# A change to a kernel

A Trainium2 kernel in Tile for eight cores. Each change is traced through the code before it is run; then its result is given, and at the end why.

## The inputs

From the reference program:

~~~python
kernel_name = 'mk_decoder_preln_d1_seqx_r4_0f9587'
~~~

The reference program's inputs, by name, type and shape, before any split over the cores:

~~~text
x: bfloat16 [4, 512, 512]
ctx_512: bfloat16 [4, 512, 128]
L0_attn_wq_w: bfloat16 [512, 512]
L0_attn_wq_b: bfloat16 [512]
L0_attn_wk_w: bfloat16 [512, 128]
L0_attn_wk_b: bfloat16 [128]
L0_attn_wv_w: bfloat16 [512, 128]
L0_attn_wv_b: bfloat16 [128]
L0_attn_o_w: bfloat16 [512, 512]
L0_attn_o_b: bfloat16 [512]
L0_xattn_W: bfloat16 [1, 256]
L0_xattn_b: bfloat16 [1]
L0_ffn_gate_w: bfloat16 [8, 512]
L0_ffn_w1: bfloat16 [8, 512, 704]
L0_ffn_w2: bfloat16 [8, 352, 512]
L0_ffn_sw1: bfloat16 [352, 512]
L0_ffn_sw2: bfloat16 [352, 512]
L0_ffn_sw3: bfloat16 [512, 352]
~~~

## The kernel

This version passes the check below.

~~~python
import numpy as np
from concourse import bass, mybir
from concourse.libnrt import PhysicalAddress, get_dma_mask_from_physical, logical_to_physical_core_id
BF = mybir.dt.bfloat16
F32 = mybir.dt.float32
AF = mybir.ActivationFunctionType
OP = mybir.AluOpType
ET = mybir.EngineType
NP_BF = mybir.dt.np(BF)
D = 512
T = 512
I = 352
E = 8
CH = ((0, 128), (128, 128), (256, 96))
EPS = 1e-5
def input_shard_spec():
    return {
        "x": (("core_a", "core_b"), None, None),
        "ctx_512": (("core_a", "core_b"), None, None),
    }
def _tables():
    half = 16
    inv = 1.0 / 10000.0 ** (np.arange(half, dtype=np.float32) / half)
    ang = np.arange(T, dtype=np.float32)[:, None] * inv[None, :]
    cos = np.tile(np.cos(ang), (1, 2)).astype(np.float32)
    sin = np.tile(np.sin(ang), (1, 2)).astype(np.float32)
    sin = sin * np.where(np.arange(32) < 16, -1.0, 1.0).astype(np.float32)[None, :]
    cs = np.concatenate([cos, sin], axis=1)
    kt = cs.reshape(4, 128, 64).transpose(1, 0, 2).reshape(128, 256)
    ident = np.eye(128, dtype=np.float32)
    per_half = []
    for h in range(2):
        own = cs.reshape(4, 2, 64, 64)[:, h]
        qt = own.reshape(2, 2, 64, 64).transpose(1, 2, 0, 3).reshape(128, 128)
        mask = np.where(np.arange(128)[:, None] <= (h * 64 + np.arange(64))[None, :], 0.0, -30000.0).astype(np.float32)
        per_half.append(np.concatenate([ident, kt, qt, mask], axis=1))
    return np.stack(per_half).astype(NP_BF)
class Clock:
    def __init__(self):
        self.free = {"pe": 1.9, "act": 1.6, "dve": 1.3, "pool": 0.6, "dma": 0.0, "sp": 0.3}
        self.w = {}
        self.r = {}
        self.rd = {}
        self.psum = set()
        self.held = set()
        self.prev = {}
        self.tags = {}
        self.cols = {}
    def key(self, ap):
        return ap.tensor.name
    def alloc(self, pool_name, bufs, tag, ap):
        lst = self.tags.setdefault((pool_name, tag), [])
        k = self.key(ap)
        if pool_name.startswith("ps"):
            self.psum.add(k)
        if len(lst) >= bufs:
            self.prev[k] = lst[-bufs]
        lst.append(k)
    def slot_free(self, pool_name, bufs, tag):
        lst = self.tags.get((pool_name, tag), [])
        if len(lst) >= bufs and lst[-bufs] in self.held:
            return 1.0e6
        return self.touched(lst[-bufs]) + 0.15 if len(lst) >= bufs else 0.0
    def hold(self, ap):
        self.held.add(self.key(ap))
    def drop(self, ap):
        self.held.discard(self.key(ap))
    def touched(self, k):
        return max(self.w.get(k, (0.0, ""))[0], self.r.get(k, 0.0))
    def avail(self, ap, eng="pe"):
        t, e = self.w.get(self.key(ap), (0.0, eng))
        if e == eng:
            return t + (0.12 if eng == "dve" else 0.0)
        return t + 0.19
    def op(self, eng, dur, reads, writes, cols=0.0):
        st = self.free[eng]
        for ap in reads:
            st = max(st, self.avail(ap, eng))
            k = self.key(ap)
            if k in self.psum and self.rd.get(k, eng) != eng:
                st = max(st, self.r.get(k, 0.0) + 0.15)
        for ap in writes:
            k = self.key(ap)
            st = max(st, self.r.get(k, 0.0))
            if k in self.prev:
                st = max(st, self.touched(self.prev.pop(k)) + 0.15)
        if eng == "pe":
            tick = int((st + 8.6) / 3.4133)
            if self.cols.get(tick - 1, 0) < 3060:
                dur *= 1.62
            self.cols[tick] = self.cols.get(tick, 0) + cols
        end = st + dur
        self.free[eng] = end
        for ap in reads:
            k = self.key(ap)
            self.r[k] = max(self.r.get(k, 0.0), end)
            self.rd[k] = eng
        for ap in writes:
            self.w[self.key(ap)] = (max(end, self.w.get(self.key(ap), (0.0, ""))[0]), eng)
        return end
def _n(ap):
    n = 1
    for d in ap.shape[1:]:
        n *= d
    return n
class Eng:
    def __init__(self, clock, name, real):
        self._c, self._name, self._real = clock, name, real
    def __getattr__(self, fn):
        real = getattr(self._real, fn)
        c, eng = self._c, self._name
        def call(*args, **kw):
            aps = {}
            if args:
                aps["out"] = args[0]
                for i, a_ in enumerate(args[1:]):
                    if hasattr(a_, "tensor"):
                        aps[i] = a_
            aps.update({k: v for k, v in kw.items() if hasattr(v, "tensor")})
            out = aps.pop("out")
            n = _n(out)
            writes = [out] + ([aps.pop("accum_out")] if "accum_out" in aps else [])
            reads = list(aps.values())
            wide = any(str(v.dtype).endswith("float32") for v in reads + [out] if _n(v) > 8)
            cols = 0.0
            if eng == "pe":
                dur = n / 1950.0
                cols = n * reads[-1].shape[0] / 128.0
                if n in (132, 256) and len(out.shape) == 3:
                    dur *= 1.8
            elif eng == "act":
                dur = 0.055 + n * 0.83e-3
            elif fn == "bn_stats":
                dur = 0.6
            elif eng == "dve":
                dur = 0.07 + n * (1.03e-3 if wide else 0.5e-3)
            elif fn == "memset":
                dur = 0.05 + n * 0.8e-3
            elif fn == "tensor_scalar":
                dur = 0.06 + n * 1.0e-3
            else:
                dur = 0.06 + n * 2.2e-3 if n > 4 else 0.5
            c.op(eng, dur, reads, writes, cols)
            return real(*args, **kw)
        return call
class Pool_:
    def __init__(self, clock, name, bufs, real):
        self.c, self.name, self.bufs, self.real = clock, name, bufs, real
    def tile(self, shape, dt, name, tag=None):
        kw = {} if tag is None else {"tag": tag}
        ap = self.real.tile(shape, dt, name=name, **kw)
        self.c.alloc(self.name, self.bufs, tag or name, ap)
        return ap
class Order:
    def __init__(self, clock, filler):
        self.c = clock
        self.streams = []
        self.filler = filler
        self.now = 0.0
    def add(self, gen):
        s = [gen, []]
        self.streams.append(s)
        self.step(s)
        return s
    def step(self, s):
        try:
            s[1] = next(s[0]) or []
        except StopIteration:
            self.streams.remove(s)
    def ready(self, s):
        t = 0.0
        gate = 0.0
        for x in s[1]:
            if isinstance(x, str):
                if x != "np":
                    gate = self.c.free[x] - 0.1
            elif callable(x):
                t = max(t, x())
            elif isinstance(x, tuple):
                t = max(t, x[0].c.slot_free(x[0].name, x[0].bufs, x[1]))
            else:
                t = max(t, self.c.avail(x))
        return max(t, min(gate, t + 0.6))
    def run(self, until=None):
        while self.streams:
            if until is not None and until():
                return
            now = self.now = max(self.now, self.c.free["pe"])
            r = [(self.ready(s), s) for s in self.streams]
            go = [s for t, s in r if t <= now + 0.04]
            pick = next((s for s in go if any(isinstance(x, str) for x in s[1])), go[0] if go else None)
            if pick is None:
                t, pick = min(r, key=lambda v: v[0])
                if self.filler is not None and t - now > 0.3:
                    self.filler(t - 0.15)
                self.now = max(now, t)
            self.step(pick)
def kernel(tc, ins, outs):
    nc = tc.nc
    with tc.manual_schedule(engines={ET.PE, ET.Activation, ET.DVE, ET.Pool}):
        _body(tc, nc, ins, outs[0])
def _body(tc, nc, ins, out):
    x, ctx = ins["x"], ins["ctx_512"]
    half_d = nc.inline_tensor(_tables(), name="half_tab")
    half_sp = nc.sync.partition_id() % 2
    half_dv = nc.vector.partition_id() % 2
    ck = Clock()
    pe, act, dve, gp = (Eng(ck, n, r) for n, r in (("pe", nc.tensor), ("act", nc.scalar), ("dve", nc.vector), ("pool", nc.gpsimd)))
    with (
        tc.sbuf_pool(name="sb", bufs=1) as sb,
        tc.sbuf_pool(name="wk", bufs=2) as wk_,
        tc.sbuf_pool(name="wa", bufs=8) as wa_,
        tc.psum_pool(name="psS", bufs=2) as psS_,
        tc.psum_pool(name="psM", bufs=2) as psM_,
        tc.psum_pool(name="psG", bufs=2) as psG_,
        tc.psum_pool(name="psY", bufs=1) as psY_,
    ):
        wk, wa = Pool_(ck, "wk", 2, wk_), Pool_(ck, "wa", 8, wa_)
        psS, psM, psG = Pool_(ck, "psS", 2, psS_), Pool_(ck, "psM", 2, psM_), Pool_(ck, "psG", 2, psG_)
        psY = Pool_(ck, "psY", 1, psY_)
        Y0_, Y1_ = (psY, "yp0"), (psY, "yp1")
        S_, M_, G_ = (psS, "S"), (psM, "misc"), (psG, "gu")
        def bank(name, slot=M_, dt=F32, shape=None):
            return slot[0].tile(shape or [128, 512], dt, name=name, tag=slot[1])
        def row(ap):
            return ap.rearrange("(o f) -> o f", o=1)
        def ld(q, out, in_, slow=1.0):
            eng = {"sp": nc.sync, "act": nc.scalar, "pool": nc.gpsimd}[q]
            eng.dma_start(out=out, in_=in_)
            cost = 0.5 if q == "pool" else 0.36
            qq = "pool" if q == "pool" else "sp"
            ck.free[qq] += cost
            size = 1
            for d in out.shape:
                size *= d
            st = max(ck.free["dma"], ck.free[qq] + 1.0)
            ck.free["dma"] = st + size * 2 / 330e3 * slow
            k = ck.key(out)
            ck.w[k] = (max(ck.w.get(k, (0.0, ""))[0], ck.free["dma"] + 0.9), "dma")
        xs = [sb.tile([128, D], BF, name=f"xs{j}", tag=f"xs{j}") for j in range(4)]
        ld("sp", xs[0][:], x[0, 0:128, :])
        ld("act", xs[1][:], x[0, 128:256, :])
        htab = sb.tile([128, 128 + 256 + 128 + 64], BF, name="htab")
        ld("sp", htab[:], half_d[bass.ds(half_sp, 1), :, :].rearrange("o p f -> (o p) f"))
        ident = htab[:, 0:128]
        ktab = htab[:, 128:384].rearrange("p (j s d) -> p j s d", j=4, s=2)
        qtab = htab[:, 384:512].rearrange("p (t s d) -> p t s d", t=2, s=2)
        mask = htab[:, 512:576]
        wkv = sb.tile([128, 4, 256], BF, name="wkv")
        ld("act", wkv[:, :, 0:128], ins["L0_attn_wk_w"].rearrange("(k p) f -> p k f", p=128), 2.0)
        ld("sp", wkv[:, :, 128:256], ins["L0_attn_wv_w"].rearrange("(k p) f -> p k f", p=128), 2.0)
        brow = sb.tile([1, 768], BF, name="brow")
        orow = sb.tile([1, 512], BF, name="orow")
        wx = sb.tile([128, 2], BF, name="wx")
        xb = sb.tile([128, 1], BF, name="xb")
        ld("pool", brow[:, 512:640], row(ins["L0_attn_wk_b"]))
        ld("pool", brow[:, 640:768], row(ins["L0_attn_wv_b"]))
        ld("pool", brow[:, 0:512], row(ins["L0_attn_wq_b"]))
        ld("pool", orow[:], row(ins["L0_attn_o_b"]))
        ld("pool", wx[:], ins["L0_xattn_W"].rearrange("o (c p) -> p (o c)", p=128))
        ld("pool", xb[:], row(ins["L0_xattn_b"]).broadcast_to([128, 1]))
        wq_s = sb.tile([128, 4, D], BF, name="wq_s")
        ld("act", wq_s[:], ins["L0_attn_wq_w"].rearrange("(k p) f -> p k f", p=128))
        for j in range(2, 4):
            ld("sp", xs[j][:], x[0, j * 128:(j + 1) * 128, :])
        ctxs = sb.tile([128, 4, 128], BF, name="ctxs")
        ld("sp", ctxs[:], ctx[0].rearrange("(j p) d -> p j d", p=128), 2.0)
        xo = sb.tile([128, 2, D], BF, name="xo")
        xr = x.rearrange("o (j hh r) f -> (o j) hh r f", hh=2, r=64)
        for t in range(2):
            for jj in range(2):
                ld("sp", xo[jj * 64:(jj + 1) * 64, t, :], xr[2 * t + jj, bass.ds(half_sp, 1), :, :].rearrange("o r f -> (o r) f"))
        gate = sb.tile([8, D], BF, name="gate")
        ld("sp", gate[:], ins["L0_ffn_gate_w"][:, :])
        wo_s = sb.tile([128, 4, D], BF, name="wo_s")
        ld("sp", wo_s[:], ins["L0_attn_o_w"].rearrange("(k p) f -> p k f", p=128))
        sw_raw = [sb.tile([128, 3, D], BF, name=f"sw_raw{w}") for w in range(2)]
        for w, nm in enumerate(("L0_ffn_sw1", "L0_ffn_sw2")):
            ld("sp", sw_raw[w][:, 0:2, :], ins[nm][0:256, :].rearrange("(k p) f -> p k f", p=128))
            ld("sp", sw_raw[w][0:96, 2, :], ins[nm][256:352, :])
        sw3_raw = sb.tile([128, 4, I], BF, name="sw3_raw")
        ld("sp", sw3_raw[:], ins["L0_ffn_sw3"].rearrange("(k p) f -> p k f", p=128))
        w1 = []
        w2 = []
        for e in range(E):
            w1.append(sb.tile([128, 4, 2 * I], BF, name=f"w1_{e}"))
            w2.append(sb.tile([128, 3, D], BF, name=f"w2_{e}"))
            ld("sp", w1[e][:], ins["L0_ffn_w1"][e].rearrange("(k p) f -> p k f", p=128))
            ld("sp", w2[e][:, 0:2, :], ins["L0_ffn_w2"][e, 0:256, :].rearrange("(k p) f -> p k f", p=128))
            ld("sp", w2[e][0:96, 2, :], ins["L0_ffn_w2"][e, 256:352, :])
        warm = sb.tile([128, 256], BF, name="warm")
        nc.vector.memset(warm[:], 0.25)
        ones = sb.tile([1, 128], BF, name="ones")
        nc.vector.memset(ones[:], 1.0)
        mhalf = sb.tile([128, 2], F32, name="mhalf")
        nc.vector.memset(mhalf[:], -0.5)
        vaug = [sb.tile([128, 2, 4, 33], BF, name=f"vaug{t}") for t in range(2)]
        actw = sb.tile([128, 1], F32, name="actw")
        nc.scalar.activation(out=actw[:], in_=mhalf[:, 0:1], func=AF.Exp)
        cwb = [sb.tile([128, E + 1, 128], BF, name=f"cwb{t}") for t in range(2)]
        krz = sb.tile([128, 2, 640], BF, name="krz")
        P = [[sb.tile([128, 2 * t + 2, 4, 128], BF, name=f"P{t}{b}") for b in range(2)] for t in range(2)]
        every = [sb.tile([128, 8, D], BF, name=f"every{t}") for t in range(2)]
        sink = psY.tile([128, D], F32, name="sink", tag="yp1")
        for t in range(2):
            nc.vector.memset(vaug[t][:], 1.0)
        for t in range(2):
            for b in range(2):
                nc.vector.memset(P[t][b][:, 2 * t + 1, :, 0:64], 0.0)
        nc.gpsimd.memset(krz[:].rearrange("p a b -> p (a b)").bitcast(F32), 0.0)
        ck.free["pool"] = 4.3
        for t in range(2):
            nc.vector.memset(cwb[t][:, 0, :], 0.5)
        ck.free["dve"] = 3.3
        ck.free["act"] = 3.1
        def dummies(until):
            while ck.free["pe"] < until and ck.cols.get(int((ck.free["pe"] + 8.6) / 3.4133), 0) < 3200:
                pe.matmul(sink[:, 0:256], warm[:, 0:128], warm[:, 0:256], start=True, stop=True)
        def evac(out, in_):
            n = _n(out)
            ta = max(ck.free["act"], ck.avail(in_, "act")) + n * 0.83e-3
            td = max(ck.free["dve"], ck.avail(in_, "dve")) + n * 0.55e-3
            if ta < td:
                act.copy(out=out, in_=in_)
            else:
                dve.tensor_copy(out=out, in_=in_)
        DV_, AC_, NP_ = "dve", "act", "np"
        def later(d):
            at = max(order.now, ck.free["pe"]) + d
            return lambda: at
        def rstd_of(var_ap, dst, n):
            ve = wk.tile([128, n], F32, name="ve")
            dve.tensor_scalar(out=ve[:], in0=var_ap, scalar1=EPS, scalar2=None, op0=OP.add)
            gp.tensor_tensor(out=dst, in0=ve[:], in1=mhalf[:, 0:n], op=OP.pow)
        xnT = [sb.tile([128, 4, 128], BF, name=f"xnT{j}") for j in range(4)]
        xown = [sb.tile([128, 4, 128], BF, name=f"xown{t}") for t in range(2)]
        kT = [sb.tile([128, 2, 4, 128], BF, name=f"kT{t}") for t in range(2)]
        qT = [sb.tile([128, 4, 128], BF, name=f"qT{t}") for t in range(2)]
        def stage_qkv(t):
            Q_ = (M_, G_)[t]
            st = sb.tile([128, 2, 6], F32, name=f"st{t}")
            mv = sb.tile([128, 2, 2], F32, name=f"mv{t}")
            xns = []
            if t == 0:
                rs = []
                for jj in range(2):
                    yield [xs[jj], DV_]
                    dve.bn_stats(out=st[:, jj, :], in_=xs[jj][:])
                    dve.bn_aggr(out=mv[:, jj, :], in_=st[:, jj, :])
                    rs.append(wk.tile([128, 1], F32, name=f"rs{jj}"))
                    rstd_of(mv[:, jj, 1:2], rs[jj][:], 1)
                for jj in range(2):
                    yield [rs[jj], DV_]
                    xn = sb.tile([128, D], BF, name=f"xn{jj}")
                    dve.tensor_scalar(out=xn[:], in0=xs[jj][:], scalar1=mv[:, jj, 0:1], scalar2=rs[jj][:],
                                      op0=OP.subtract, op1=OP.mult)
                    xns.append(xn)
            else:
                sm, nm, ss, ve, rr = (sb.tile([128, 2], F32, name=f"ln1_{q}") for q in range(5))
                for jj in range(2):
                    yield [xs[2 + jj], AC_]
                    xn = sb.tile([128, D], BF, name=f"xn{2 + jj}")
                    act.activation(out=xn[:], in_=xs[2 + jj][:], func=AF.Identity, accum_out=sm[:, jj:jj + 1])
                    xns.append(xn)
                yield [sm, NP_]
                gp.tensor_scalar(out=nm[:], in0=sm[:], scalar1=-1.0 / D, scalar2=None, op0=OP.mult)
                for jj in range(2):
                    yield [nm, AC_]
                    act.activation(out=xns[jj][:], in_=xs[2 + jj][:], func=AF.Square, bias=nm[:, jj:jj + 1], accum_out=ss[:, jj:jj + 1])
                yield [ss, NP_]
                gp.tensor_scalar(out=ve[:], in0=ss[:], scalar1=1.0 / D, scalar2=EPS, op0=OP.mult, op1=OP.add)
                gp.tensor_tensor(out=rr[:], in0=ve[:], in1=mhalf[:], op=OP.pow)
                for jj in range(2):
                    yield [rr, NP_]
                    gp.tensor_scalar(out=xns[jj][:], in0=xs[2 + jj][:], scalar1=nm[:, jj:jj + 1], scalar2=rr[:, jj:jj + 1], op0=OP.add, op1=OP.mult)
            for jj in range(2):
                yield [xns[jj], htab, Q_]
                tp = bank("tp", Q_, BF, [128, 4, 128])
                for k in range(4):
                    pe.transpose(tp[:, k, :], xns[jj][:, k * 128:(k + 1) * 128], ident)
                evac(xnT[2 * t + jj][:], tp[:])
                yield [xnT[2 * t + jj], DV_]
                dve.tensor_copy(out=xown[t][:, :, jj * 64:(jj + 1) * 64],
                                in_=xnT[2 * t + jj][:].rearrange("p k (h r) -> p k h r", h=2)[:, :, bass.ds(half_dv, 1), :].rearrange("p k h r -> p k (h r)"))
            yield [wkv, brow, Q_]
            kvp = bank("kvp", Q_)
            ck.hold(kvp)
            for jj in range(2):
                yield [xnT[2 * t + jj]]
                for k in range(4):
                    pe.matmul(kvp[:, jj * 256:(jj + 1) * 256], xnT[2 * t + jj][:, k, :], wkv[:, k, :], start=(k == 0), stop=False)
                pe.matmul(kvp[:, jj * 256:(jj + 1) * 256], ones[:], brow[:, 512:768], start=False, stop=True)
            qc = wk.tile([128, 16, 32], BF, name="qc")
            qs = wk.tile([128, 16, 32], BF, name="qs")
            qr = wk.tile([128, 4, 4, 32], BF, name="qr")
            kc = wk.tile([128, 2, 4, 32], BF, name="kc")
            ks = wk.tile([128, 2, 4, 32], BF, name="ks")
            kr = krz
            kr_d = kr[:].rearrange("p j (g r) -> p j g r", g=4)[:, :, :, 0:32]
            def q_proj():
                yield [xown[t], wq_s, Q_]
                qp = bank("qp", Q_)
                ck.hold(qp)
                for k in range(4):
                    if k == 2:
                        yield []
                    pe.matmul(qp[:], xown[t][:, k, :], wq_s[:, k, :], start=(k == 0), stop=False)
                pe.matmul(qp[:], ones[:], brow[:, 0:512], start=False, stop=True)
                return qp
            kt_ = ktab[:, 2 * t:2 * t + 2]
            ke = (dve, gp)[t]
            kvin = kvp
            if t == 1:
                kvin = sb.tile([128, D], BF, name="kv_sb", tag="xs1")
                yield [kvp, AC_]
                act.copy(out=kvin[:], in_=kvp[:])
                ck.drop(kvp)
            kv4 = kvin[:].rearrange("p (j s f) -> p j s f", j=2, s=2)
            kin = kv4[:, :, 0, :].rearrange("p j (g d) -> p j g d", g=4)
            if t == 0:
                qp = yield from q_proj()
            yield [kvin, (DV_, NP_)[t]]
            ke.tensor_tensor(out=kc[:], in0=kin, in1=kt_[:, :, 0:1, :].broadcast_to([128, 2, 4, 32]), op=OP.mult)
            for s_ in range(2):
                ke.tensor_tensor(out=ks[:, :, :, s_ * 16:(s_ + 1) * 16], in0=kin[:, :, :, (1 - s_) * 16:(2 - s_) * 16],
                                 in1=kt_[:, :, 1:2, s_ * 16:(s_ + 1) * 16].broadcast_to([128, 2, 4, 16]), op=OP.mult)
            ke.tensor_tensor(out=kr_d, in0=kc[:], in1=ks[:], op=OP.add)
            va = dict(out=vaug[t][:, :, :, 0:32], in_=kv4[:, :, 1, :].rearrange("p j (g d) -> p j g d", g=4))
            if t == 0:
                act.copy(**va)
                ck.drop(kvp)
            else:
                gp.tensor_copy(**va)
                qp = yield from q_proj()
            qin = qp
            if t == 1:
                qin = sb.tile([128, D], BF, name="q_sb", tag="xs0")
                yield [qp, AC_]
                act.copy(out=qin[:], in_=qp[:])
                ck.drop(qp)
            src = qin[:].rearrange("p (h d) -> p h d", h=16)
            yield [qin, DV_]
            dve.tensor_tensor(out=qc[:], in0=src, in1=qtab[:, t, 0:1, :].broadcast_to([128, 16, 32]), op=OP.mult)
            yield [kr, Q_]
            tk = bank("tk", Q_, BF, [128, 2, 4, 128])
            for jj in range(2):
                for g in range(4):
                    pe.transpose(tk[:, jj, g, :], kr[:, jj, g * 128:(g + 1) * 128], ident)
            act.copy(out=kT[t][:], in_=tk[:])
            for s_ in range(2):
                yield [DV_]
                dve.tensor_tensor(out=qs[:, :, s_ * 16:(s_ + 1) * 16], in0=src[:, :, (1 - s_) * 16:(2 - s_) * 16],
                                  in1=qtab[:, t, 1:2, s_ * 16:(s_ + 1) * 16].broadcast_to([128, 16, 16]), op=OP.mult)
            ck.drop(qp)
            yield [DV_]
            dve.tensor_tensor(out=qr[:].rearrange("p c g d -> p g c d"), in0=qc[:].rearrange("p (g c) d -> p g c d", g=4),
                              in1=qs[:].rearrange("p (g c) d -> p g c d", g=4), op=OP.add)
            yield [qr, Q_]
            tq = bank("tq", Q_, BF, [128, 4, 128])
            for c in range(4):
                pe.transpose(tq[:, c, :], qr[:, c].rearrange("p g d -> p (g d)"), ident)
            evac(qT[t][:], tq[:])
        scale = 1.0 / float(np.sqrt(np.float32(32)))
        attn = [sb.tile([128, D], BF, name=f"attn{t}") for t in range(2)]
        def stage_attn(t):
            nkb = 2 * t + 2
            mb = mask[:, None, :].broadcast_to([128, 4, 64])
            def pv_of(g):
                Pg = P[t][g % 2]
                pv = bank("pv")
                for c in range(4):
                    for kb in range(nkb):
                        pe.matmul(pv[:, c * 33:(c + 1) * 33], Pg[:, kb, c, :], vaug[kb // 2][:, kb % 2, g, :],
                                  start=(kb == 0), stop=(kb == nkb - 1))
                pv3 = pv[:, 0:132].rearrange("p (c d) -> p c d", c=4)
                rc = wk.tile([128, 4, 1], F32, name="rc")
                dve.reciprocal(out=rc[:], in_=pv3[:, :, 32:33])
                dve.tensor_tensor(out=attn[t][:, g * 128:(g + 1) * 128].rearrange("p (c d) -> p c d", c=4),
                                  in0=pv3[:, :, 0:32], in1=rc[:].broadcast_to([128, 4, 32]), op=OP.mult)
            for g in range(4):
                Pg = P[t][g % 2]
                for kb in range(nkb):
                    yield [kT[kb // 2], qT[t], S_]
                    S = psS.tile([128, 4, 128], F32, name="S", tag="S")
                    diag = kb - 2 * t
                    lo_q = 64 if diag == 1 else 0
                    pe.matmul(S[:, :, lo_q:128], kT[kb // 2][:, kb % 2, g, :], qT[t][:, :, lo_q:128], start=True, stop=(diag < 0))
                    if diag >= 0:
                        pe.matmul(S[:, :, diag * 64:diag * 64 + 64], ident, mb, start=False, stop=True)
                    act.activation(out=Pg[:, kb, :, lo_q:128], in_=S[:, :, lo_q:128], func=AF.Exp, scale=scale)
                    if kb == 1 and g > 0:
                        yield [P[t][(g - 1) % 2], M_]
                        pv_of(g - 1)
            state[f"attn{t}"] = True
            yield [P[t][1], M_]
            pv_of(3)
        t2 = [sb.tile([128, D], BF, name=f"t2_{t}") for t in range(2)]
        ctxT = sb.tile([128, 4, 2, 64], BF, name="ctxT")
        gateT = sb.tile([128, 4, 8], BF, name="gateT")
        def stage_sig():
            yield [ctxs, G_]
            tp = bank("tpc", G_, BF, [128, 4, 128])
            for j in range(4):
                pe.transpose(tp[:, j, :], ctxs[:, j, :], ident)
            act.copy(out=ctxT[:].rearrange("p j h r -> p j (h r)"), in_=tp[:])
            cto = sb.tile([128, 4, 64], BF, name="cto")
            dve.tensor_copy(out=cto[:], in_=ctxT[:, :, bass.ds(half_dv, 1), :].rearrange("p j h r -> p j (h r)"))
            yield [gate, G_]
            tg = bank("tg", G_, BF, [128, 4, 8])
            for k in range(4):
                pe.transpose(tg[:, k, :], gate[:, k * 128:(k + 1) * 128], ident[0:8, 0:8])
            act.copy(out=gateT[:], in_=tg[:])
            yield [cto, G_, wx, xb]
            si = bank("si", G_)
            for t in range(2):
                pe.matmul(si[:, t:t + 1], cto[:, 2 * t:2 * t + 2, :].rearrange("p j r -> p (j r)"), wx[:, 0:1], start=True, stop=True)
            bias = sb.tile([128, 2], F32, name="sgb")
            dve.tensor_scalar(out=bias[:], in0=si[:, 0:2], scalar1=xb[:], scalar2=0.5, op0=OP.add, op1=OP.mult)
            yield [G_]
            sj = bank("sj", G_)
            ck.hold(sj)
            pe.matmul(sj[:], wx[:, 1:2].broadcast_to([128, 128]), ctxT[:].rearrange("p j h r -> p (j h r)"), start=True, stop=True)
            for t in range(2):
                yield [bias, sj, AC_]
                act.activation(out=t2[t][:], in_=sj[:], func=AF.Tanh, bias=bias[:, t:t + 1], scale=0.5)
                gp.tensor_scalar(out=t2[t][:], in0=t2[t][:], scalar1=0.3, scalar2=0.3, op0=OP.mult, op1=OP.add)
            ck.drop(sj)
        sw1T = sb.tile([128, 4, 2 * I], BF, name="sw1T")
        sw3T = sb.tile([128, 3, D], BF, name="sw3T")
        state = {}
        def idle():
            return min(ck.free["dve"], ck.free["act"]) - 0.2
        def stage_shared_w():
            for w in range(2):
                for i, (o, n) in enumerate(CH):
                    yield [sw_raw[w], Y0_, idle]
                    tp = bank("tps", Y0_, BF, [128, 4, 128])
                    for k in range(4):
                        pe.transpose(tp[:, k, 0:n], sw_raw[w][0:n, i, k * 128:(k + 1) * 128], ident[0:n, 0:n])
                    evac(sw1T[:, :, w * I + o:w * I + o + n], tp[:, :, 0:n])
            for i, (o, n) in enumerate(CH):
                yield [sw3_raw, Y0_, idle]
                tp = bank("tps3", Y0_, BF, [128, 4, 128])
                for k in range(4):
                    pe.transpose(tp[0:n, k, :], sw3_raw[:, k, o:o + n], ident)
                evac(sw3T[0:n, i, :].rearrange("p (k h) -> p k h", k=4), tp[0:n])
            state["shared"] = True
        x2 = [sb.tile([128, D], F32, name=f"x2_{t}") for t in range(2)]
        cc2 = [sb.tile([128, 1], F32, name=f"cc2_{t}") for t in range(2)]
        hT = [sb.tile([128, 4, 128], BF, name=f"hT{t}") for t in range(2)]
        def stage_mid(t):
            yield [xo, M_, orow]
            op = bank("op")
            ck.hold(op)
            pe.matmul(op[:], ident, xo[:, t, :], start=True, stop=False)
            pe.matmul(op[:], ones[:], orow[:], start=False, stop=False)
            yield [attn[t], M_]
            tp = bank("tpa", M_, BF, [128, 4, 128])
            for k in range(4):
                pe.transpose(tp[:, k, :], attn[t][:, k * 128:(k + 1) * 128], ident)
            aT = wk.tile([128, 4, 128], BF, name="aT")
            evac(aT[:], tp[:])
            yield [aT, wo_s]
            for k in range(4):
                pe.matmul(op[:], aT[:, k, :], wo_s[:, k, :], start=False, stop=(k == 3))
            x1 = op
            yield [op, DV_]
            st = wk.tile([128, 6], F32, name="st2")
            mv = wk.tile([128, 2], F32, name="mv2")
            r = wk.tile([128, 1], F32, name="r2")
            dve.bn_stats(out=st[:], in_=x1[:])
            dve.bn_aggr(out=mv[:], in_=st[:])
            rstd_of(mv[:, 1:2], r[:], 1)
            yield [r, t2[t], DV_]
            a = wk.tile([128, 1], F32, name="a2")
            dve.tensor_scalar(out=a[:], in0=r[:], scalar1=0.4, scalar2=1.0, op0=OP.mult, op1=OP.add)
            dve.scalar_tensor_tensor(out=x2[t][:], in0=x1[:], scalar=a[:], in1=t2[t][:], op0=OP.mult, op1=OP.add)
            ck.drop(op)
            st3 = wk.tile([128, 6], F32, name="st3")
            mv3 = wk.tile([128, 2], F32, name="mv3")
            r3 = wk.tile([128, 1], F32, name="r3")
            dve.bn_stats(out=st3[:], in_=x2[t][:])
            dve.bn_aggr(out=mv3[:], in_=st3[:])
            rstd_of(mv3[:, 1:2], r3[:], 1)
            dve.tensor_scalar(out=cc2[t][:], in0=r[:], scalar1=mv[:, 0:1], scalar2=-0.4, op0=OP.mult, op1=OP.mult)
            yield [r3, DV_]
            hi = wk.tile([128, D], BF, name="hi")
            dve.tensor_scalar(out=hi[:], in0=x2[t][:], scalar1=mv3[:, 0:1], scalar2=r3[:], op0=OP.subtract, op1=OP.mult)
            yield [hi, M_]
            tph = bank("tph", M_, BF, [128, 4, 128])
            for k in range(4):
                pe.transpose(tph[:, k, :], hi[:, k * 128:(k + 1) * 128], ident)
            evac(hT[t][:], tph[:])
            state[f"h{t}"] = True
            lo = wk.tile([128, D], BF, name="lo")
            xf = wk.tile([128, D], F32, name="xf")
            yield [DV_]
            dve.tensor_scalar(out=xf[:], in0=x2[t][:], scalar1=mv3[:, 0:1], scalar2=r3[:], op0=OP.subtract, op1=OP.mult)
            yield [DV_]
            dve.tensor_tensor(out=lo[:], in0=xf[:], in1=hi[:], op=OP.subtract)
            yield [lo, M_]
            tpl = bank("tpl", M_, BF, [128, 4, 128])
            for k in range(4):
                pe.transpose(tpl[:, k, :], lo[:, k * 128:(k + 1) * 128], ident)
            loT = wk.tile([128, 4, 128], BF, name="loT")
            evac(loT[:], tpl[:])
            yield [loT, hT[t], gateT, M_]
            lg = bank("lg")
            ck.hold(lg)
            for k in range(4):
                pe.matmul(lg[:, 0:8], hT[t][:, k, :], gateT[:, k, :], start=(k == 0), stop=False)
            for k in range(4):
                pe.matmul(lg[:, 0:8], loT[:, k, :], gateT[:, k, :], start=False, stop=(k == 3))
            yield [lg, DV_]
            mx = wk.tile([128, 8], F32, name="mx")
            dve.max(out=mx[:], in_=lg[:, 0:8])
            nmx = wk.tile([128, 1], F32, name="nmx")
            dve.tensor_scalar(out=nmx[:], in0=mx[:, 0:1], scalar1=-1.0, scalar2=None, op0=OP.mult)
            ex = wk.tile([128, 8], F32, name="ex")
            se = wk.tile([128, 1], F32, name="se")
            act.activation(out=ex[:], in_=lg[:, 0:8], func=AF.Exp, bias=nmx[:], scale=1.0, accum_out=se[:])
            ck.drop(lg)
            yield [se, DV_]
            rse = wk.tile([128, 1], F32, name="rse")
            dve.reciprocal(out=rse[:], in_=se[:])
            sc = wk.tile([128, 8], F32, name="sc")
            dve.tensor_scalar(out=sc[:], in0=ex[:], scalar1=rse[:], scalar2=None, op0=OP.mult)
            ms = wk.tile([128, 8], F32, name="ms")
            dve.max(out=ms[:], in_=sc[:])
            den = wk.tile([128, 1], F32, name="den")
            dve.tensor_scalar(out=den[:], in0=ms[:, 0:1], scalar1=ms[:, 1:2], scalar2=1e-20, op0=OP.add, op1=OP.add)
            dve.reciprocal(out=den[:], in_=den[:])
            mk = wk.tile([128, 8], F32, name="mk")
            dve.tensor_scalar(out=mk[:], in0=sc[:], scalar1=ms[:, 1:2], scalar2=den[:], op0=OP.is_ge, op1=OP.mult)
            cw = wk.tile([128, 8], BF, name="cw")
            dve.scalar_tensor_tensor(out=cw[:], in0=sc[:], scalar=0.5, in1=mk[:], op0=OP.mult, op1=OP.mult)
            for hf in range(2):
                yield [cw, M_]
                cb = bank("cb")
                for e in range(4):
                    pe.matmul(cb[:, e * 128:(e + 1) * 128], cw[:, hf * 4 + e:hf * 4 + e + 1].broadcast_to([128, 128]), ident,
                              start=True, stop=True)
                evac(cwb[t][:, hf * 4 + 1:hf * 4 + 5, :], cb[:].rearrange("p (e q) -> p e q", e=4))
            state[f"cw{t}"] = True
        def w_in(e):
            return sw1T if e == E else w1[e]
        def w_out(e):
            return sw3T if e == E else w2[e]
        oS = [sb.tile([128, D], BF, name=f"oS{t}") for t in range(2)]
        def ffn_streams(t, es):
            jobs = []
            for a in range(0, len(es), 2):
                pair = es[a:a + 2]
                for e in pair:
                    jobs.append([(e, 0), (e, 1)])
                jobs.append([(e, 2) for e in pair])
            total = sum(len(j) for j in jobs)
            filled, warmed, unscaled, ready = [], [], [], []
            live = {"up": True, "th": True}
            def scale_act(job, ac, n):
                as_ = wa.tile([128, 256], BF, name="as_")
                e, w = (job[0][0] + 1) % (E + 1), 128 * len(job)
                if all(q == E for q, _ in job):
                    gp.tensor_scalar(out=as_[0:n, 0:w], in0=ac[0:n, 0:w], scalar1=0.5, scalar2=None, op0=OP.mult)
                else:
                    if job[0][0] == job[-1][0]:
                        cb = cwb[t][0:n, e:e + 1, :].broadcast_to([n, len(job), 128])
                    else:
                        cb = cwb[t][0:n, e:e + 2, :]
                    gp.tensor_tensor(out=as_[0:n, 0:w].rearrange("p (s q) -> p s q", q=128),
                                     in0=ac[0:n, 0:w].rearrange("p (s q) -> p s q", q=128), in1=cb, op=OP.mult)
                ready.append((job, as_, n))
            def flush():
                while unscaled and (f"cw{t}" in state or all(e == E for e, _ in unscaled[0][0])):
                    scale_act(*unscaled.pop(0))
            def slots():
                return [G_] + ([S_] if "attn1" in state else [])
            def free_slot():
                return min(ck.slot_free(p.name, p.bufs, tag) for p, tag in slots())
            def up():
                for job in jobs:
                    yield [free_slot, hT[t], lambda: 0.0 if f"h{t}" in state else 1.0e6,
                           lambda: 0.0 if len(unscaled) + len(ready) + len(filled) + len(warmed) < 7 else 1.0e6] + [w_in(e) for e, _ in job]
                    gu = bank("gu", min(slots(), key=lambda q: ck.slot_free(q[0].name, q[0].bufs, q[1])))
                    ck.hold(gu)
                    n = CH[job[0][1]][1]
                    for s_, (e, i) in enumerate(job):
                        o = CH[i][0]
                        for part in range(2):
                            if s_ + part > 0:
                                yield []
                            dst = gu[0:n, part * 256 + s_ * 128:part * 256 + (s_ + 1) * 128]
                            for k in range(4):
                                pe.matmul(dst, w_in(e)[:, k, part * I + o:part * I + o + n], hT[t][:, k, :],
                                          start=(k == 0), stop=(k == 3))
                    filled.append((job, gu, n))
                live["up"] = False
            def tanh_():
                while live["up"] or filled:
                    yield [lambda: 0.0 if filled else 1.0e6 if live["up"] else 0.0, NP_]
                    if not filled:
                        break
                    yield [filled[0][1], AC_]
                    job, gu, n = filled.pop(0)
                    w = 128 * len(job)
                    th = wk.tile([128, 256], BF, name="th")
                    act.activation(out=th[0:n, 0:w], in_=gu[0:n, 0:w], func=AF.Tanh, scale=0.5)
                    warmed.append((job, gu, n, th))
                live["th"] = False
            def gate_():
                while live["th"] or warmed or unscaled:
                    yield [lambda: 0.0 if warmed or (unscaled and f"cw{t}" in state) else 1.0e6 if live["th"] or unscaled else 0.0, NP_]
                    flush()
                    if not warmed:
                        continue
                    yield [warmed[0][3], DV_]
                    job, gu, n, th = warmed.pop(0)
                    w = 128 * len(job)
                    sg = wk.tile([128, 256], F32, name="sg")
                    dve.scalar_tensor_tensor(out=sg[0:n, 0:w], in0=th[0:n, 0:w], scalar=1.0, in1=gu[0:n, 0:w], op0=OP.add, op1=OP.mult)
                    ac = wa.tile([128, 256], BF, name="ac")
                    dve.tensor_tensor(out=ac[0:n, 0:w], in0=sg[0:n, 0:w], in1=gu[0:n, 256:256 + w], op=OP.mult)
                    ck.drop(gu)
                    unscaled.append((job, ac, n))
                    flush()
            def down():
                yp = None
                n_down = 0
                while n_down < total:
                    yield [lambda: max([ck.avail(ready[0][1])] + [ck.avail(w_out(e)) for e, _ in ready[0][0]]) if ready else 1.0e6]
                    if yp is None:
                        yp = psY.tile([128, D], F32, name=f"yacc{t}", tag=f"yp{t}")
                    job, as_, n = ready.pop(0)
                    for s_, (e, i) in enumerate(job):
                        pe.matmul(yp[:], as_[0:n, s_ * 128:(s_ + 1) * 128], w_out(e)[0:n, i, :],
                                  start=(n_down == 0), stop=(n_down == total - 1))
                        n_down += 1
                yield [yp, DV_]
                dve.scalar_tensor_tensor(out=oS[t][:], in0=x2[t][:], scalar=cc2[t][:], in1=yp[:], op0=OP.add, op1=OP.add)
                state[f"o{t}"] = True
            return [tanh_(), gate_(), down(), up()]
        ov = out.rearrange("b (t jj hh r) f -> b t jj hh r f", t=2, jj=2, hh=2, r=64)
        def stage_out(cc, t):
            recv = cc.sems[t]
            for arm in tc.SwitchCoreId([ET.Pool], n=128):
                lg = arm.logical
                rank = lg % 8
                root = PhysicalAddress.from_phys(logical_to_physical_core_id(lg - rank, arm.node_id_4, trn_type="TRN2"))
                m = get_dma_mask_from_physical(arm.pa.phys, root.phys)
                cc.remote_dma(every[t][:, rank, :], oS[t][:], remote_sem=recv, pid=root.pnc, routing_id=root.rid, dma_engine_mask=m)
                if rank == 0:
                    tot = 0
                    for r in range(8):
                        src = PhysicalAddress.from_phys(logical_to_physical_core_id(lg + r, arm.node_id_4, trn_type="TRN2"))
                        tot += bin(get_dma_mask_from_physical(src.phys, root.phys)).count("1")
                    cc.wait_inc(recv, tot, acquire=[every[t][:]])
            for jj in range(2):
                for hh in range(2):
                    nc.sync.dma_start(out=ov[:, t, jj, hh].rearrange("b r f -> r b f"),
                                      in_=every[t][jj * 64:(jj + 1) * 64].rearrange("p (b hh) f -> p b hh f", hh=2)[:, :, hh, :])
        order = Order(ck, dummies)
        def chain(t):
            yield from stage_qkv(t)
            if t == 1:
                yield [lambda: 0.0 if "attn0" in state else 1.0e6]
            yield from stage_attn(t)
            yield from stage_mid(t)
        def clear():
            for t in range(2):
                ev = every[t][:].rearrange("p e f -> p (e f)").bitcast(F32)
                for q in range(4):
                    yield [lambda: ck.free["pool"] + 0.05, NP_]
                    gp.memset(ev[:, q * 512:(q + 1) * 512], 0.0)
            state["clear"] = True
        dummies(6.0)
        order.add(chain(0))
        order.add(stage_sig())
        order.add(chain(1))
        order.add(stage_shared_w())
        order.add(clear())
        order.run(until=lambda: all(k in state for k in ("h0", "shared", "clear")))
        order.filler = None
        with tc.collective(replica_groups=[list(range(8))], shared_outs=[every[0][:], every[1][:]], sems=2) as cc:
            for t in range(2):
                for g in ffn_streams(t, [E] + list(range(E))):
                    order.add(g)
            order.run(until=lambda: "o0" in state)
            stage_out(cc, 0)
            order.run()
            stage_out(cc, 1)
~~~

## The check

Each version is built for the chip and then run in the instruction-level simulator with its race detector on. The run must end, and the outputs must be finite and agree with the reference within bounds. A version can fail by a data race, a semaphore race, a deadlock, NaN or inf, wrong values, a read of memory that it has not written, or a refusal by the build. The simulator fills memory that was never written with NaN and refuses most reads of bytes that still belong to an earlier tile. Tile gives a tile its slot at its first write; tiles of one tag take their slots in the order in which the code first writes them, while other ready work may be reordered; a deadlock over slots is found when the kernel is built.

## Change 1, to the kernel above

~~~diff
--- before.py
+++ after.py
@@ -13,6 +13,7 @@
 E = 8
 CH = ((0, 128), (128, 128), (256, 96))
 EPS = 1e-5
+QLIM, KLIM = 370.0, 553.0
 def input_shard_spec():
     return {
         "x": (("core_a", "core_b"), None, None),
@@ -333,6 +334,7 @@
             dve.tensor_scalar(out=ve[:], in0=var_ap, scalar1=EPS, scalar2=None, op0=OP.add)
             gp.tensor_tensor(out=dst, in0=ve[:], in1=mhalf[:, 0:n], op=OP.pow)
         xnT = [sb.tile([128, 4, 128], BF, name=f"xnT{j}") for j in range(4)]
+        kr_of, qr_of = {}, {}
         xown = [sb.tile([128, 4, 128], BF, name=f"xown{t}") for t in range(2)]
         kT = [sb.tile([128, 2, 4, 128], BF, name=f"kT{t}") for t in range(2)]
         qT = [sb.tile([128, 4, 128], BF, name=f"qT{t}") for t in range(2)]
@@ -419,7 +421,7 @@
             kin = kv4[:, :, 0, :].rearrange("p j (g d) -> p j g d", g=4)
             if t == 0:
                 qp = yield from q_proj()
-            yield [kvin, (DV_, NP_)[t]]
+            yield [kvin, (DV_, NP_)[t], lambda: 0.0 if t == 0 or "sq0" in state else 1.0e6]
             ke.tensor_tensor(out=kc[:], in0=kin, in1=kt_[:, :, 0:1, :].broadcast_to([128, 2, 4, 32]), op=OP.mult)
             for s_ in range(2):
                 ke.tensor_tensor(out=ks[:, :, :, s_ * 16:(s_ + 1) * 16], in0=kin[:, :, :, (1 - s_) * 16:(2 - s_) * 16],
@@ -447,6 +449,7 @@
                 for g in range(4):
                     pe.transpose(tk[:, jj, g, :], kr[:, jj, g * 128:(g + 1) * 128], ident)
             act.copy(out=kT[t][:], in_=tk[:])
+            kr_of[t] = kr_d
             for s_ in range(2):
                 yield [DV_]
                 dve.tensor_tensor(out=qs[:, :, s_ * 16:(s_ + 1) * 16], in0=src[:, :, (1 - s_) * 16:(2 - s_) * 16],
@@ -455,11 +458,38 @@
             yield [DV_]
             dve.tensor_tensor(out=qr[:].rearrange("p c g d -> p g c d"), in0=qc[:].rearrange("p (g c) d -> p g c d", g=4),
                               in1=qs[:].rearrange("p (g c) d -> p g c d", g=4), op=OP.add)
+            qr_of[t] = qr
             yield [qr, Q_]
             tq = bank("tq", Q_, BF, [128, 4, 128])
             for c in range(4):
                 pe.transpose(tq[:, c, :], qr[:, c].rearrange("p g d -> p (g d)"), ident)
             evac(qT[t][:], tq[:])
+        over = [sb.tile([128, 2], F32, name=f"over{t}") for t in range(2)]
+        flag = [sb.tile([1, 1], mybir.dt.int32, name=f"flag{t}") for t in range(2)]
+        def stage_range(t):
+            yield [qT[t], kT[t], NP_]
+            sq = sb.tile([128, 24, 32], BF, name="sq", tag="sq")
+            gp.tensor_tensor(out=sq[:, 16:24, :].rearrange("p (j g) d -> p j g d", j=2), in0=kr_of[t], in1=kr_of[t], op=OP.mult)
+            qf = qr_of[t][:].rearrange("p c g d -> p (c g) d")
+            gp.tensor_tensor(out=sq[:, 0:16, :], in0=qf, in1=qf, op=OP.mult)
+            state[f"sq{t}"] = True
+            yield [sq, DV_]
+            nrm = wk.tile([128, 24], F32, name="nrm")
+            dve.tensor_reduce(out=nrm[:], in_=sq[:], op=OP.add, axis=mybir.AxisListType.X)
+            mx = wk.tile([128, 2], F32, name="nmax")
+            dve.tensor_reduce(out=mx[:, 0:1], in_=nrm[:, 0:16], op=OP.max, axis=mybir.AxisListType.X)
+            dve.tensor_reduce(out=mx[:, 1:2], in_=nrm[:, 16:24], op=OP.max, axis=mybir.AxisListType.X)
+            dve.tensor_scalar(out=over[t][:, 0:1], in0=mx[:, 0:1], scalar1=1.0 / QLIM, scalar2=None, op0=OP.mult)
+            dve.tensor_scalar(out=over[t][:, 1:2], in0=mx[:, 1:2], scalar1=1.0 / KLIM, scalar2=None, op0=OP.mult)
+            if t == 1:
+                dve.tensor_tensor(out=over[1][:, 1:2], in0=over[1][:, 1:2], in1=over[0][:, 1:2], op=OP.max)
+            bad = wk.tile([128, 1], BF, name="bad")
+            dve.tensor_scalar(out=bad[:], in0=over[t][:, 0:1], scalar1=over[t][:, 1:2], scalar2=1.0, op0=OP.max, op1=OP.is_gt)
+            yield [bad, Y0_ if t == 0 else M_]
+            cnt = bank("cnt", Y0_ if t == 0 else M_)
+            pe.matmul(cnt[0:1, 0:1], bad[:], warm[:, 0:1], start=True, stop=True)
+            dve.tensor_scalar(out=flag[t][:], in0=cnt[0:1, 0:1], scalar1=4.0, scalar2=None, op0=OP.mult)
+            state[f"flag{t}"] = True
         scale = 1.0 / float(np.sqrt(np.float32(32)))
         attn = [sb.tile([128, D], BF, name=f"attn{t}") for t in range(2)]
         def stage_attn(t):
@@ -494,6 +524,43 @@
             state[f"attn{t}"] = True
             yield [P[t][1], M_]
             pv_of(3)
+        def guarded_attn(t):
+            nkb = 2 * t + 2
+            n = nkb * 128
+            fl = nc.values_load(flag[t][:], engines=[ET.PE, ET.Activation, ET.DVE], min_val=0, max_val=128)
+            with tc.If(fl != 0):
+                mz = [wk.tile([128, 128], BF, name=f"mz{d}") for d in range(2)]
+                big = 1.0e30 / 30000.0
+                nc.vector.memset(mz[0][:], 0.0)
+                nc.vector.memset(mz[1][:], -1.0e30)
+                for d in range(2):
+                    nc.vector.tensor_scalar(out=mz[d][:, d * 64:(d + 1) * 64], in0=mask, scalar1=big, scalar2=None, op0=OP.mult)
+                Pq, PT = P[t][1], P[t][0]
+                for g in range(4):
+                    for c in range(4):
+                        S = psS.tile([128, 512], F32, name="Sg", tag="S")
+                        for tb in range(t + 1):
+                            last = tb == t
+                            nc.tensor.matmul(S[:, tb * 256:(tb + 1) * 256], qT[t][:, c, :], kT[tb][:, :, g, :], start=True, stop=not last)
+                        for d in range(2):
+                            lo = (2 * t + d) * 128
+                            nc.tensor.matmul(S[:, lo:lo + 128], mz[d][:], ident, start=False, stop=(d == 1))
+                        m = wk.tile([128, 1], F32, name="gm")
+                        nc.vector.tensor_reduce(out=m[:], in_=S[:, 0:n], op=OP.max, axis=mybir.AxisListType.X)
+                        nc.vector.tensor_scalar(out=m[:], in0=m[:], scalar1=-scale, scalar2=None, op0=OP.mult)
+                        nc.scalar.activation(out=Pq[:, :, 0, :], in_=S[:, 0:n].rearrange("p (b q) -> p b q", b=nkb), func=AF.Exp,
+                                             bias=m[:], scale=scale)
+                        tp = bank("gtp", M_, BF, [128, 4, 128])
+                        for kb in range(nkb):
+                            nc.tensor.transpose(tp[:, kb, :], Pq[:, kb, 0, :], ident)
+                        nc.scalar.copy(out=PT[:, :, 0, :], in_=tp[:, 0:nkb, :])
+                        pv = bank("gpv", M_)
+                        for kb in range(nkb):
+                            nc.tensor.matmul(pv[:, 0:33], PT[:, kb, 0, :], vaug[kb // 2][:, kb % 2, g, :], start=(kb == 0), stop=(kb == nkb - 1))
+                        rc = wk.tile([128, 1], F32, name="grc")
+                        nc.vector.reciprocal(out=rc[:], in_=pv[:, 32:33])
+                        nc.vector.tensor_scalar(out=attn[t][:, g * 128 + c * 32:g * 128 + (c + 1) * 32], in0=pv[:, 0:32],
+                                                scalar1=rc[:], scalar2=None, op0=OP.mult)
         t2 = [sb.tile([128, D], BF, name=f"t2_{t}") for t in range(2)]
         ctxT = sb.tile([128, 4, 2, 64], BF, name="ctxT")
         gateT = sb.tile([128, 4, 8], BF, name="gateT")
@@ -763,7 +830,10 @@
             yield from stage_qkv(t)
             if t == 1:
                 yield [lambda: 0.0 if "attn0" in state else 1.0e6]
+            order.add(stage_range(t))
             yield from stage_attn(t)
+            yield [attn[t], lambda: 0.0 if f"flag{t}" in state else 1.0e6]
+            guarded_attn(t)
             yield from stage_mid(t)
         def clear():
             for t in range(2):
~~~

### Trace

1. The diff, hunk by hunk.
 - Constants `QLIM, KLIM`.
 - Dicts `kr_of, qr_of`, holding access patterns only.
 - `stage_qkv`: the yield before `kc` also waits for `"sq0"` when t is 1. Two lines record `kr_d` and `qr`.
 - `stage_range`: SBUF tiles `over`, `flag`, `sq` (tag `sq`, one slot) and small `wk` tiles; a PSUM tile `cnt` on tag `yp0` (t=0) or `misc` (t=1).
 - `guarded_attn`: a register load on PE, Activation and DVE, then an If. Inside are `Sg` on tag `S` and `gtp`, `gpv` on tag `misc`, with writes to `P[t]` and `attn[t]`.
 - `chain`: adds `stage_range(t)` and calls `guarded_attn(t)` between attention and `stage_mid`.

2. Could `krz` be overwritten before `stage_range(0)` squares it? `kr_d` is a view of the single `krz`. At t=1 the rotary writes into it wait for `state["sq0"]`, set after both Pool multiplies are emitted. `stage_range(0)` is added when `stage_qkv(0)` ends, and that does not depend on chain 1, so the new wait is not circular. Pool issues the later write after the read, and Tile orders the pair. Closed.

3. Shapes in `stage_range`. `sq` is [128,24,32]; the slice 16:24 viewed as (2,4,32) matches `kr_d`, and 0:16 matches `qr` flattened. The reduces give [128,24], then two [128,1]. `bad` is 0 or 1. The matmul with `warm` at 0.25 gives count/4; times 4 is the count, at most 128, which fits `max_val=128`. PSUM is read by DVE only, so the PSUM page's ban on GpSimd is respected. `nrm` and both reduce outputs are F32. Every byte of `sq`, `over` and `flag` is written before its read.

4. Does `cnt` for t=0 meet a held bank? Tag `yp0` is otherwise used by `tps`, `tps3`, whose write and evacuation sit in one step, and by `yacc0`, which cannot appear before `h0`. `h0` follows `guarded_attn(0)`, which needs `flag0`. Closed.

5. The guarded mathematics. For t=1, two score matmuls with start=True write columns 0:256 and 256:512 of one bank. The second start clears the bank's written bits, but the first half is finished and t=1 masks land only on 256:512, whose bits the second matmul has set. The Trainium skill's PSUM page says a start clears bits and not data, so columns 0:256 survive. `mz[d]` as the stationary operand gives out[q,k] = mz[k,q], the right orientation. `P[t][0]` and `P[t][1]` have no other reader after `pv_of(3)`. If the flag is zero the block is skipped. No wrong value appears.

6. SBUF growth: `sq` 1536 bytes, `mz` about 1 KiB over two slots, the rest tens to hundreds of bytes. Small.

7. Slots inside the If at t=0. `Sg` takes tag `S` 16 times over two slots; `gtp` and `gpv` take `misc` 32 times over two. These allocations have no yield naming `S_` or `M_`, and no check of `ck.held`. Is any such slot held across a yield then? `kvp` and `qp` of chain 1 are on `G_`; `stage_sig` uses `G_`. Attention tiles `S` and `pv` are written and consumed in one step. `stage_mid(0)` has not begun, and no FFN stream exists before `h0`. So t=0 closes.

8. The same at t=1. The order of lines in `stage_attn(1)` is `state["attn1"] = True`, then `yield [P[t][1], M_]`, `pv_of(3)`, then in `chain` `yield [attn[t], ...]`, and only then `guarded_attn(1)`. Meanwhile `slots()` returns `[G_] + ([S_] if "attn1" in state else [])`. From the moment `attn1` is set, `up()` of block 0 may put `gu` on tag `S`, with `ck.hold(gu)`. It stays held until `gate_` emits its two DVE reads, several yields later.

9. What follows if one `gu` sits on tag `S` when `guarded_attn(1)` is emitted? The 16 `Sg` tiles share two slots, one of which is then held. The If likely waits for the release of `gu`. That release needs the tanh on Activation and the multiply on DVE, emitted after the If. All three engines are in `manual_schedule` and the If is a discrete unit on them, so these cannot move ahead of it. If the If waits for that slot, there is a cycle. The build sees the body whether or not the flag would be zero at run time.

10. Is FFN 0 running by then? It starts once `h0`, `shared` and `clear` are set. Attention 1 has 16 exponentials of about 0.48 µs, near 8 µs of Activation plus copies. From `attn0` to `h0` the modelled chain (transposes, output projection, two bn_stats, two rstd trips, `hi`) is also around 8 µs. The `"attn1" in state` test only means something if FFN work can begin before attention 1 ends. Between `attn1` and the call lie the last PV matmuls, `rc` and a multiply, roughly 1 µs in which PE is offered to `up()`.

11. Does a later FFN start remove the hazard? `stage_mid(0)` shares `misc`: `op` is held until `x2` is formed, `lg` until the exponential. If either is live at the call, the 32 `gtp`/`gpv` allocations share `misc` with the held slot and the same cycle likely forms. `pv_of(3)` asked for one free `misc` slot only, and the call itself asks for none. A safe window exists between these holds, decided by the `Clock` model's numbers, which cannot be evaluated exactly by hand.

12. Weighing. The arithmetic, the `krz` reuse and the t=0 guard hold. The riskiest access is the unguarded `Sg`/`gtp`/`gpv` allocation at t=1 against held `gu`, `lg` or `op`; no printed line closes it. The forecast is a deadlock over slots at build, likely but dependent on the modelled order; passing is the alternative.

Verdict before the run: it deadlocks (chance of passing: 35 in 100).

### Result

The version was refused by the build.

~~~text
ValueError: Not enough space for pool "wa" with 8 kb per partition, max_allocated=0 in MemoryType.SB. There was 6.65625 kb per partition left
Pool allocated at kernel.py:258
~~~

## Trying a fix

The message says that pool `wa` needs 8 kb: `as_` and `ac` are 512 bytes each, times 8 buffers, 8192 bytes. Left are 6.65625 kb, 6816 bytes, so 1376 are missing. The change added 1664 bytes to `sb` (`sq` 1536; `over` and `flag` 128) and 1472 to `wk`, of which `mz` is 1024. Step 6 called this small. At least 1376 bytes must return. Only `sq` is large enough alone, and `wk` tag `xf` already owns two 2048-byte slots, used only in `stage_mid`. Shrinking `wa` would disturb the FFN queue.

The same kind of slip, taking space without asking, is in steps 8 to 11: `guarded_attn(1)` uses tags `S` and `misc` while `gu`, `op` or `lg` may hold a slot. The call needs a gate for `misc`, and `S` must stay closed until after it.

~~~diff
--- before.py
+++ after.py
@@ -469,5 +469,5 @@
         def stage_range(t):
             yield [qT[t], kT[t], NP_]
-            sq = sb.tile([128, 24, 32], BF, name="sq", tag="sq")
+            sq = wk.tile([128, 24, 32], BF, name="sq", tag="xf")
             gp.tensor_tensor(out=sq[:, 16:24, :].rearrange("p (j g) d -> p j g d", j=2), in0=kr_of[t], in1=kr_of[t], op=OP.mult)
             qf = qr_of[t][:].rearrange("p c g d -> p (c g) d")
@@ -742,5 +742,5 @@
                     scale_act(*unscaled.pop(0))
             def slots():
-                return [G_] + ([S_] if "attn1" in state else [])
+                return [G_] + ([S_] if "guard1" in state else [])
             def free_slot():
                 return min(ck.slot_free(p.name, p.bufs, tag) for p, tag in slots())
@@ -833,6 +833,8 @@
             order.add(stage_range(t))
             yield from stage_attn(t)
-            yield [attn[t], lambda: 0.0 if f"flag{t}" in state else 1.0e6]
+            yield [attn[t], lambda: 0.0 if f"flag{t}" in state else 1.0e6,
+                   lambda: 1.0e6 if any(k in ck.held for k in ck.tags.get(("psM", "misc"), [])) else 0.0]
             guarded_attn(t)
+            state[f"guard{t}"] = True
             yield from stage_mid(t)
         def clear():
~~~

Removing `sq` from `sb` leaves 6816 + 1536 = 8352 bytes for the 8192 of `wa`, 160 to spare. On tag `xf`, `flag0` puts the readers of `sq` 0 before the first `xf`, and `flag1` those of `sq` 1 before the second, so at most two tiles are live. `op` and `lg` are dropped by chain 0 without chain 1, so the new gate opens. Remaining risks are hidden SBUF needs above 160 bytes and the unrun If path. Chance of passing: 72 in 100.

The patched version passed the check.

The pass confirms that moving `sq` to tag `xf` supplies the missing space; the patched version was not run on a chip. It cures the space fault at its source. The gates on `misc` and `S` were tested only with that move, so "The call needs a gate" and "must stay closed" are unproven. They add order beyond the space repair: block 0 loses early use of `S`. Moving the `mz` tiles alone would have returned at most 1024 of the 1376 bytes. The pass does not show that the body of the If was ever executed.

## Why change 1 failed

The deciding rule follows from the message and the printed shapes: a pool is placed whole, with every slot of every tag, in what the pools before it leave, and a branch that may be skipped at run time saves nothing. Before the change, 1760 spare bytes, derived from that message, protected `wa`; the growth of 3136 bytes used them up.

On a chip. The build refuses this version, so no program exists and nothing reaches a chip.

The trace in hindsight. Step 6 went wrong: "SBUF growth: `sq` 1536 bytes, `mz` about 1 KiB over two slots, the rest tens to hundreds of bytes. Small." It assumed spare room without forming the total, though every shape is printed.

Padded to 32 bytes, the kernel before the change sums to 177984 bytes in `sb`, 24896 in `wk` and 8192 in `wa`: 211072. The Trainium skill's SBUF page gives about 208 KiB usable, 212992 bytes, so about 1920 are free against a growth of 3136. The message implies 1760 free, if the printed tiles are the whole growth; the 160 bytes between are not explained by the printed lines, and do not alter the verdict.

Steps 8 to 12 forecast a slot deadlock at t=1. No run shown reported one. The failing version stopped at the space check, and the patched version carried gates against the cycle, so its pass does not show that they were needed. Step 9 described a possible order; step 12 ranked it as likely without showing that it occurs. Step 10 also overcounted: four of its 16 exponentials have `lo_q` of 64 and half the width, so by the `Clock` formula they take about 0.27 µs each and the 16 sum to about 6.8 µs, not near 8.

To carry over. When a change adds tiles to a kernel whose weights and buffers nearly fill SBUF, add up every pool in bytes, with each tag multiplied by its slots and small tiles padded, before calling growth small. Tiles inside a conditional block count in full.
